# A change to a kernel

A Trainium2 kernel in raw Bass. Each change is traced through the code before it is run; then its result is given, and at the end why.

## The kernel

This version passes the check below. Parts that the changes do not touch are left out, as marked.

~~~python
from contextlib import ExitStack
import numpy as np
import concourse.bass as bass
# ... lines 4 to 9 stand in the diff
P = 128
N = 3125
E = 103125
D = 128
MUL = 32
HEADS = 4
C = D // HEADS
BUCKETS = -(-N // P)
NP = BUCKETS * P
TILES = -(-E // P)
EP = TILES * P
RUN = TILES
ITEMS = TILES + BUCKETS - 1
RING = 16
TURNS = -(-ITEMS // RING)
ITEMS_RUN = TURNS * RING
IBLK = -(-ITEMS_RUN // P)
IPAD = IBLK * P
# ... lines 28 to 30 left out
BIG = 1e30
FAR = float(1 << 20)
LN_EPS = 1e-5
CHUNKS = [(c, min(c + 512, NP)) for c in range(0, NP, 512)]
# ... lines 35 to 40 stand in the diff
        "lnbb", "ipb2", "pnw", "pnb", "tab2", "g1b", "g2b", "n1w", "n1b", "n2w", "n2b"]
def gnn_kernel(nc, io, out):
    with ExitStack() as ctx:
        def sb(name, shape, dt=F32):
            return ctx.enter_context(nc.sbuf_tensor(name, shape, dt))
        sems = {}
        def S(name):
            if name not in sems:
                sems[name] = ctx.enter_context(nc.semaphore(name))
            return sems[name]
        def dram(name, shape, dt=F32):
            return nc.dram_tensor(name, shape, dt).ap()
        ps = ctx.enter_context(nc.psum_tensor("ps", [P, 8 * 512], F32))
        acc = ps[:, 0:NP]
        side = ps[:, 7 * 512:8 * 512]
        W = sb("weights", [P, len(WEIGHTS) * P])
# ... lines 57 to 59 left out
        ident = w["ident"]
        wfc1 = sb("wfc1", [10, 100])
        att = sb("att", [P, 16])
        attw = sb("attw", [P, 8])
        ones = sb("ones", [P, 2 * P])
# ... lines 65 to 73 stand in the diff
        dloc = sb("dloc", [P, IPAD])
        srcI = sb("srcI", [P, IPAD], I32)
        src_scan = sb("src_scan", [P, RUN], I32)
# ... lines 77 to 84 stand in the diff
            return node[:, i * BUCKETS:(i + k) * BUCKETS]
        nodeid, cnt, rowptr, nextptr, deg, invdeg, has, dinv = (nd(i) for i in range(8))
        a8, aeloop8 = nd(8, 8), nd(16, 8)
        nodei = sb("nodei", [P, 3 * BUCKETS], I32)
        rowsel, end_i, start_i = (nodei[:, i * BUCKETS:(i + 1) * BUCKETS] for i in range(3))
        gat = sb("gat", [P, 24 * BUCKETS])
# ... lines 91 to 96 stand in the diff
        keepT = sb("keepT", [8, 2 * P])
        carry = hot[0:8, 0:P + 1]
# ... lines 99 to 113 stand in the diff
        pen_keep = big[:, 6 * SLOT:6 * SLOT + RUN]
# ... lines 115 to 119 left out
        sh_rows = edge[:, 0:IBLK * 512]
        shT = edge[:, 3 * NP:3 * NP + 4 * IPAD]
        after = 3 * NP + 4 * IPAD
# ... lines 123 to 128 left out
        edgew = rows[:, 0:4 * D]
# ... lines 130 to 141 stand in the diff
        def _(sp):
            def load(dst, src, sem="loads"):
                sp.dma_start(dst, src).then_inc(S(sem), 16)
# ... lines 145 to 148 left out
            load(V[:], io["vectors"])
# ... lines 150 to 156 stand in the diff
            sp.dma_start(rp_d[NP:NP + P].rearrange("(p b) -> p b", p=P), small[:, 0:1]).then_inc(S("rp_out"), 16)
# ... lines 158 to 162 left out
            for r in range(2):
                sp.dma_start(item_d[r].rearrange("(c p) -> p c", p=P),
                             item_i[:, r * IBLK:(r + 1) * IBLK]).then_inc(S("item_out"), 16)
# ... lines 166 to 168 left out
            sp.wait_ge(S("slots_free"), 1)
# ... lines 170 to 192 stand in the diff
            load(edgew[:, 2 * D:4 * D], io["att_edge"].to_broadcast([P, 2 * D]), "ew_in")
# ... lines 194 to 206 left out
            for g in range(2):
# ... lines 208 to 214 stand in the diff
                sp.wait_ge(S("run8_out"), 16)
# ... lines 216 to 225 left out
        def _(pool):
            pool.iota(iota[:], [[1, P]], base=0, channel_multiplier=0,
                      allow_small_or_imprecise_dtypes=True).then_inc(S("iotas"), 1)
            pool.iota(nodeid, [[P, BUCKETS]], base=0, channel_multiplier=1,
# ... lines 230 to 235 stand in the diff
            for b in range(BUCKETS):
                gather(G[2][:, b * P:(b + 1) * P].bitcast(I32), io["dst_rows"], rowsel[:, b:b + 1], "ptr_rows")
            pool.wait_ge(S("items_ready"), 1)
            for c in range(IBLK):
# ... lines 240 to 259 stand in the diff
                pool.wait_ge(S("asrc_out"), 16 * (g + 1))
# ... lines 261 to 275 left out
                pool.wait_ge(S("p_out"), 16 * (g + 1))
# ... lines 277 to 284 stand in the diff
                for a, b in CHUNKS:
                    for k, (wt, x) in enumerate(pairs):
                        last = pe.matmul(ps[:, a:b], wt, x[:, a:b], start=(k == 0), stop=(k == len(pairs) - 1))
                last.then_inc(S(sem), 1)
            def turn(x, sem):
                for b in range(BUCKETS):
                    last = pe.transpose(ps[:, b * P:(b + 1) * P], x[:, b * P:(b + 1) * P], ident)
                last.then_inc(S(sem), 1)
# ... lines 293 to 299 left out
            def norm(xs, n):
                avg = ones[:, 0:P] if len(xs) == 1 else ones[:, P:2 * P]
                dense([(avg, x) for x, _ in xs], "norm_mean")
                pe.wait_ge(S("norm_sq"), n)
                dense([(avg, q) for _, q in xs], "norm_var")
            def small_turn(n, k):
                pe.wait_ge(S("scan_last"), n)
# ... lines 307 to 327 stand in the diff
            pe.wait_ge(S("item_f32"), 1)
            for k in range(2):
                for c in range(IBLK):
                    last = pe.transpose(ps[:, k * 1024 + c * P:k * 1024 + (c + 1) * P],
# ... lines 332 to 370 stand in the diff
            def edge_w(i, k, u):
# ... lines 372 to 399 left out
            for u in range(3):
# ... lines 401 to 407 stand in the diff
            pe.wait_ge(S("layer_done"), 3)
            pe.matmul(side[:, 0:2], ones[:, 0:P], small[:, 16:18], start=True, stop=True).then_inc(S("tw_mean"), 1)
            pe.wait_ge(S("tw_sqs"), 1)
            pe.matmul(side[:, 8:11], ones[:, 0:P], small[:, 22:25], start=True, stop=True).then_inc(S("tw_moments"), 1)
# ... lines 412 to 464 left out
            for g in range(2):
# ... lines 466 to 468 left out
                for b in range(BUCKETS):
                    last = pe.matmul(side[:, b * 8:(b + 1) * 8], G[1][:, b * P:(b + 1) * P], att[:, 8 * g:8 * g + 8],
                                     start=True, stop=True, skip_group_check=True)
                last.then_inc(S("a8_ps"), 1)
                turn(G[1], "rowsT")
                pe.wait_ge(S("a8"), g + 1)
                small_turn(2 + 3 * g, 4)
# ... lines 476 to 485 stand in the diff
                norm([(G[0], G[2])], 6 + g)
            pe.wait_ge(S("norm_in"), 7)
            norm([(G[0], G[2])], 8)
            pe.wait_ge(S("layer_done"), 4)
            turn(G[0], "outT")
        @block.scalar
        def _(act):
            def norm(xs, n):
                act.wait_ge(S("norm_cent"), n)
                for x, q in xs:
                    last = nc.scalar.activation(q, x, ACT.Square)
                last.then_inc(S("norm_sq"), 1)
                act.wait_ge(S("norm_var"), n)
                nc.scalar.activation(xs[0][1], acc, ACT.Sqrt, bias=eps[:]).then_inc(S("norm_std"), 1)
            def rows_out(n):
                act.wait_ge(S("rowsT"), n)
                if n > 1:
                    act.wait_ge(S("table_out"), 16 * (n - 1))
# ... lines 504 to 522 stand in the diff
                    act.wait_ge(S("hid_ps"), i * RING + (u + RING + 1))
                    act.wait_ge(S("w_ps"), i * RING + (u + 1))
                    nc.scalar.activation(hid_ring[:, (u % 4) * P:(u % 4 + 1) * P],
                                         ps[0:100, (u % 2) * 512:(u % 2) * 512 + P], ACT.Silu,
                                         scale=float(1 / np.sqrt(10.0))).then_inc(S("silu"), 1)
# ... lines 528 to 530 left out
            act.sem_inc(S("tw_tanh"), 2)
            with act.Fori(0, ZTURNS) as i:
                for q in range(TW_STEPS):
                    act.wait_ge(S("tw2"), i * TW_STEPS + (q + TW_STEPS + 1))
                    act.wait_ge(S("tw3"), i + 1)
# ... lines 536 to 551 stand in the diff
                nc.scalar.activation(z, z, ACT.Exp).then_inc(S("prob"), 1)
                norm([(G[0], G[2])], 6 + g)
                act.wait_ge(S("elu_min"), g + 1)
# ... lines 555 to 561 stand in the diff
            vec = nc.vector
            count = [0]
            def link(ins):
                count[0] += 1
                ins.then_inc(S("dve_link"), 1)
                dve.wait_ge(S("dve_link"), count[0])
            def wide(a, k):
                return a.unsqueeze(2).to_broadcast([P, a.shape[1], k])
# ... lines 570 to 575 stand in the diff
            link(vec.memset(small[:, 0:1], float(E)))
# ... lines 577 to 609 left out
            vec.reciprocal(dinv, dinv).then_inc(S("nodevec_ready"), 1)
            th = thresh[:, 0:BUCKETS - 1]
            link(vec.tensor_copy(thresh_i[:], th))
# ... lines 613 to 618 stand in the diff
                                   wide(item_n, BUCKETS - 1), ALU.is_lt))
# ... lines 620 to 623 left out
            vec.tensor_copy(item_i[:, IBLK:2 * IBLK], item_t).then_inc(S("items_ready"), 1)
# ... lines 625 to 629 left out
            vec.tensor_tensor(cut(G[3][:, 0:IPAD], P), cut(G[3][:, 0:IPAD], P), wide(item_off, P),
                              ALU.subtract).then_inc(S("item_f32"), 1)
            dve.wait_ge(S("item_f32"), 1)
# ... lines 633 to 672 stand in the diff
                            weigh(i, i * RING + (u - HALF), u - HALF)
                        elif not first:
# ... lines 675 to 681 stand in the diff
                with dve.Fori(1, TURNS) as i:
                    turn_(i, False)
                for u in range(HALF):
                    weigh(TURNS - 1, TURNS * RING + u - HALF, u + HALF)
                passed(m)
            def norm(xs, n):
                dve.wait_ge(S("norm_mean"), n)
                for x, q in xs:
                    last = vec.tensor_tensor(x, x, acc, ALU.subtract)
                last.then_inc(S("norm_cent"), 1)
                dve.wait_ge(S("norm_std"), n)
# ... lines 693 to 725 stand in the diff
                y0, y1 = row[:, 0:MUL], cut(row[:, MUL:P], MUL)
# ... lines 727 to 730 left out
                tmp = mul_tmp[:, (u % 2) * 160:(u % 2 + 1) * 160]
# ... lines 732 to 738 stand in the diff
# ... lines 739 to 747 left out
            def add_up(i, k, u):
# ... lines 749 to 753 left out
                vec.tensor_tensor(dst, dst, cut(ps[:, o:o + 256], P), ALU.add).then_inc(S("summed"), 1)
# ... lines 755 to 761 stand in the diff
                        if not last:
# ... lines 763 to 765 left out
            dve.sem_inc(S("msg"), 2)
# ... lines 767 to 772 left out
            for u in range(HALF + 2):
# ... lines 774 to 787 stand in the diff
            w1b1, lnw = small[:, 20:22], small[:, 18:19]
            link(vec.tensor_tensor(w1b1, small[:, 16:18], side[:, 0:2], ALU.subtract))
            vec.tensor_tensor(small[:, 22:24], w1b1, w1b1[:, 0:1].to_broadcast([P, 2]), ALU.mult)
            vec.tensor_tensor(small[:, 24:25], w1b1[:, 1:2], w1b1[:, 1:2], ALU.mult).then_inc(S("tw_sqs"), 1)
# ... lines 792 to 852 left out
            for h in range(8):
                last = vec.tensor_tensor_scan(fill_v[:, :, h], keep[:], ae_v[:, :, h], 0.0, ALU.mult, ALU.add)
            link(last)
            across(fill_v, 8, False, ALU.mult, ALU.add, 0.0).then_inc(S("run8"), 1)
# ... lines 857 to 863 stand in the diff
            link(vec.tensor_copy(G[3], G[5]))
            vec.tensor_scalar(G[0], G[0], 0.0, 10.0, ALU.max, ALU.min).then_inc(S("gat_in"), 1)
            dve.wait_ge(S("aeloop_rows"), 16 * BUCKETS)
            link(vec.tensor_tensor(cut(aeloop8, 8), cut(aeloop8, 8), wide(invdeg, 8), ALU.mult))
            link(vec.tensor_tensor(cut(aeloop8, 8), cut(aeloop8, 8), wide(has, 8), ALU.mult))
            for g in range(2):
# ... lines 870 to 931 left out
# ... lines 932 to 938 stand in the diff
                dve.wait_ge(S("gatT"), g + 1)
                link(vec.scalar_tensor_tensor(G[0], acc, v[f"g{g + 1}b"], G[0], ALU.add, ALU.add))
                vec.tensor_scalar(G[0], G[0], 10.0, -10.0, ALU.min, ALU.max).then_inc(S("norm_in"), 1)
# ... lines 942 to 952 left out
            vec.tensor_tensor(G[0], G[0], G[3], ALU.add).then_inc(S("norm_in"), 1)
            norm([(G[0], G[2])], 8)
            dve.sem_inc(S("layer_done"), 1)
def layouts(x):
    def pad(a, *shape):
        out = np.zeros(shape, a.dtype)
        out[tuple(slice(0, n) for n in a.shape)] = a
        return out
# ... lines 961 to 973 left out
    split = [MUL + MUL * c + u for c in range(3)]
# ... lines 975 to 1006 left out
    for g in range(2):
        for j, name in enumerate(("src", "dst")):
# ... lines 1009 to 1015 stand in the diff
        "ea4_rows": pad(x["edge_attr_4"], EP, 4).reshape(TILES, 4 * P),
# ... lines 1017 to 1031 left out
    io = {k: nc.dram_tensor(f"in_{k}", a.shape, mybir.dt.from_np(a.dtype), kind="ExternalInput").ap()
          for k, a in arrays.items()}
# ... lines 1034 to 1037 left out
~~~

## The check

Each version is built for the chip and then run in the instruction-level simulator with its race detector on. The run must end, and the outputs must be finite and agree with the reference within bounds. A version can fail by a data race, a semaphore race, a deadlock, NaN or inf, wrong values, a read of memory that it has not written, or a refusal by the build. The simulator fills memory that was never written with NaN and refuses most reads of bytes that still belong to an earlier tile. The race detector takes semaphore waits and drains, with what follows from them, as order. Queue order serves between TensorE's matmuls and transposes, except in the row-tile case below; on another engine it does not order a compute instruction's write after an earlier compute instruction's read, whatever the distance. It also counts as data races, when nothing orders them, two engines on one PSUM bank and 32-partition quadrant, reads included; two matmuls from different row tiles of one tiling mode into one bank and quadrant; and two Pool instructions in which different Q7 cores both read or both write the same 16 partitions, the cores being counted from each operand's start partition. A wait on an engine's compute instruction covers its earlier compute instructions. Most reads of SBUF or PSUM bytes last written under another tensor's name are refused, padding included.

## Change 1, to the kernel above

~~~diff
--- before.py
+++ after.py
@@ -4,6 +4,9 @@
 from concourse import mybir
 F32 = mybir.dt.float32
 I32 = mybir.dt.int32
+BF16 = mybir.dt.bfloat16
+F16 = mybir.dt.float16
+F8 = mybir.dt.float8e4
 ALU = mybir.AluOpType
 ACT = mybir.ActivationFunctionType
 AX = mybir.AxisListType.X
@@ -35,6 +38,12 @@
 TW_COLS = 416
 TW_STEPS = ZR * P // TW_COLS
 SLOT = 3232
+MID = NP // 2
+CRING = 4
+MOST = 15
+CSPLIT = NP // 2
+PASSES = 6
+COUNTS = BUCKETS * NP // 4
 WEIGHTS = ["wn1", "ws1", "wn2", "ws2", "gcn0", "gcn1", "gcn2", "gcn3", "wy", "wsc", "wl2a", "wl2b",
            "walpha", "wfc2", "ipw1a", "ipw1b", "ipw2a", "ipw2b", "taw2", "gw0", "gw1", "ident"]
 VECS = ["bn1", "bs1", "bn2", "bs2", "gb0", "gb1", "gb2", "gb3", "ipb1a", "ipb1b", "lnwa", "lnwb", "lnba",
@@ -65,9 +74,10 @@
         zeros = sb("zeros", [1, P])
         iota = sb("iota", [P, P])
         eps = sb("eps", [P, 1])
-        big = sb("big", [P, 7 * SLOT])
+        mem = sb("mem", [P, 7 * SLOT + 20 * RUN])
+        big = mem[:, 0:7 * SLOT]
         G = [big[:, i * SLOT:i * SLOT + NP] for i in range(7)]
-        edge = sb("edge", [P, 20 * RUN])
+        edge = mem[:, 7 * SLOT:7 * SLOT + 20 * RUN]
         fillw = edge[:, 0:8 * RUN]
         ae = edge[:, 8 * RUN:16 * RUN]
         z = edge[:, 16 * RUN:20 * RUN]
@@ -77,8 +87,9 @@
         keep = sb("keep", [P, RUN])
         still = sb("still", [P, RUN])
         bk_row = sb("bk_row", [1, IPAD], I32)
-        rows = sb("rows", [P, RING * P])
-        hot = sb("hot", [P, RING * P])
+        rings = sb("rings", [P, 2 * RING * P])
+        rows = rings[:, 0:RING * P]
+        hot = rings[:, RING * P:2 * RING * P]
         idx_ring = sb("idx_ring", [P, 2 * ZR], I32)
         node = sb("node", [P, 24 * BUCKETS])
         def nd(i, k=1):
@@ -91,6 +102,8 @@
         zmax, sseg, ploop, rs = (gat[:, 4 * i * BUCKETS:4 * (i + 1) * BUCKETS] for i in range(4))
         am = gat[:, 16 * BUCKETS:24 * BUCKETS]
         small = sb("small", [P, 48])
+        over = gat[:, 0:BUCKETS + 1]
+        flag = sb("flag", [1, 1], I32)
         item_f, thresh = rows[:, 0:8 * IBLK], rows[:, P:P + BUCKETS]
         item_i = sb("item_i", [P, 2 * IBLK], I32)
         thresh_i = sb("thresh_i", [P, BUCKETS - 1], I32)
@@ -99,15 +112,27 @@
         carry_in = sb("carry_in", [P, 8])
         rp_d = dram("rp_d", [NP + P])
         item_d = dram("item_d", [2, IPAD], I32)
+        alt_tab = dram("alt_tab", [NP, D])
         nodevec_d = dram("nodevec_d", [2, NP])
-        tabs = [io["x_rows"]] + [dram(f"tab{i}", [NP, D]) for i in range(1, 9)]
+        tabs = [dram(f"tab{i}", [NP, D]) for i in range(3)]
         seg_d = dram("seg_d", [EP, 8])
         run8_d = dram("run8_d", [EP, 8])
         run4_d = [dram(f"run4_{i}", [EP, 4]) for i in range(4)]
         p_d = [dram(f"p_{i}", [EP, 4]) for i in range(2)]
         asrc_d = [dram(f"asrc_{i}", [NP, 4]) for i in range(2)]
         tw_d = dram("tw_d", [3, EP])
-        invdeg_bc, dinv_bc, attr_bc = G[0], G[1], G[1]
+        deg_bc, xT, attr_bc = G[0], G[1], G[5]
+        parts16 = [mem[:, 4 * SLOT + i * CSPLIT:4 * SLOT + (i + 1) * CSPLIT].bitcast(BF16) for i in range(3)]
+        rest = rings[:, 0:NP]
+        counts = mem[:, 7 * SLOT + 20 * RUN - COUNTS:7 * SLOT + 20 * RUN].bitcast(F8) \
+            .rearrange("p (s d) -> p s d", s=BUCKETS)
+        assert 4 * SLOT + 3 * CSPLIT <= 7 * SLOT + 20 * RUN - COUNTS
+        src_hot = mem[:, 2 * SLOT:2 * SLOT + CRING * CSPLIT].bitcast(BF16)
+        dst_hot = hot[:, 0:CRING * P // 2].bitcast(BF16)
+        node_iota = G[5]
+        node_iota16 = G[4][:, 0:CSPLIT].bitcast(F16)
+        src_f = G[4][:, CSPLIT:CSPLIT + IPAD]
+        over_junk = G[5][:, 0:CSPLIT].bitcast(BF16)
         tw_ring = big[0:3, 0:2 * ZR * P]
         tw_act, tw_th = G[2][:, 0:ZR * P], G[3][:, 0:ZR * P]
         run = big[:, 5 * SLOT:5 * SLOT + 4 * RUN]
@@ -130,12 +155,15 @@
         z_v, run_v = (a.rearrange("p (j h) -> p j h", h=4) for a in (z, run))
         fill_v, ae_v = (a.rearrange("p (j h) -> p j h", h=8) for a in (fillw, ae))
         t_time, t_tr, t_r, t_one, t_std, t_var = (fillw[:, i * RUN:(i + 1) * RUN] for i in range(6))
-        LOADS = 7
+        LOADS = 6
         HALF = RING // 2
         INV, INV2 = float(1 / np.sqrt(MUL)), float(1 / np.sqrt(2 * MUL))
         def hold(eng, sem, val):
             eng.wait_ge(sem, val)
             eng.sem_inc(S("holds"), 1)
+        def alt_flag(eng):
+            eng.wait_ge(S("flag"), 1)
+            return eng.value_load(flag[0:1, 0:1], min_val=0, max_val=1)
         ctx.enter_context(nc.allow_non_contiguous_dma(reason="small node-major arrays"))
         block = ctx.enter_context(nc.Block())
         @block.sync
@@ -150,7 +178,6 @@
             load(src_scan[:], io["src_rows"].rearrange("t e -> (t e)").rearrange("(p j) -> p j", p=P))
             load(wfc1[:], io["wfc1"])
             load(att[:], io["att"])
-            load(G[5], io["xT"])
             load(small[:, 16:20], io["ta_cols"])
             sp.wait_ge(S("rowptr_ready"), 1)
             sp.dma_start(rp_d[0:NP].rearrange("(b p) -> p b", p=P), rowptr).then_inc(S("rp_out"), 16)
@@ -170,23 +197,35 @@
             sp.dma_start(nodevec_d[0].rearrange("(b p) -> p b", p=P), invdeg).then_inc(S("nodevec_out"), 16)
             sp.dma_start(nodevec_d[1].rearrange("(b p) -> p b", p=P), dinv).then_inc(S("nodevec_out"), 16)
             sp.wait_ge(S("nodevec_out"), 32)
-            load(invdeg_bc, nodevec_d[0:1, :].to_broadcast([P, NP]), "nodevec_in")
-            load(dinv_bc, nodevec_d[1:2, :].to_broadcast([P, NP]), "nodevec_in")
+            load(deg_bc, nodevec_d[0:1, :].to_broadcast([P, NP]), "nodevec_in")
+            load(xT, io["xT"], "x_in")
             def store_table(i):
                 sp.wait_ge(S("table_rows"), i)
-                sp.dma_start(tabs[i].rearrange("(b p) f -> p b f", p=P),
+                sp.dma_start(tabs[i - 1].rearrange("(b p) f -> p b f", p=P),
                              G[4].rearrange("p (b f) -> p b f", f=D)).then_inc(S("table_out"), 16)
-            for i in range(1, 6):
-                store_table(i)
+            def alt_table(n):
+                sp.wait_ge(S("y"), n + 1)
+                sp.dma_start(alt_tab.rearrange("(b p) f -> p b f", p=P),
+                             G[2].rearrange("p (b f) -> p b f", f=D)).then_inc(S("alt_table_out"), 16)
+            alt = alt_flag(sp)
+            for n in range(2):
+                with sp.If(alt > 0):
+                    alt_table(n)
+            sp.wait_ge(S("agg"), 2)
+            load(deg_bc, nodevec_d[1:2, :].to_broadcast([P, NP]), "nodevec_in")
+            for n in range(2, PASSES):
+                with sp.If(alt > 0):
+                    alt_table(n)
             sp.wait_ge(S("layer_done"), 2)
+            load(deg_bc, nodevec_d[0:1, :].to_broadcast([P, NP]), "nodevec_in")
             load(attr_bc, io["attr"].to_broadcast([P, NP]), "attr_in")
-            store_table(6)
+            store_table(1)
             with sp.Fori(0, TURNS) as i:
                 for u in range(RING):
                     t = sp.value_load(item_d[1:2, bass.ds(i * RING + u, 1)], min_val=0, max_val=TILES - 1)
                     sp.wait_ge(S("hid_ps"), i * RING + (u + 1))
                     sp.dma_start(ea_ring[:, u * P:(u + 1) * P],
-                                 io["ea10T"][:, bass.ds(t * P, P)]).then_inc(S(f"ea_in{u}"), 16)
+                                 io["ea10T"][:, bass.ds(t * P, P)]).then_inc(S(f"ea_in{u // 4}"), 16)
             sp.wait_ge(S("layer_done"), 3)
             load(t_time, io["ew_jp"].rearrange("(p j) -> p j", p=P), "ew_in")
             load(edgew[:, 0:2 * D], io["edgew"], "ew_in")
@@ -208,7 +247,7 @@
                 sp.wait_ge(S("a8"), g + 1)
                 sp.dma_start(asrc_d[g].rearrange("(b p) h -> p b h", p=P),
                              a8.rearrange("p (b h) -> p b h", h=8)[:, :, 0:4]).then_inc(S("asrc_out"), 16)
-                store_table(7 + g)
+                store_table(2 + g)
                 sp.wait_ge(S("runmax"), g + 1)
                 sp.dma_start(run4_d[2 * g].rearrange("(p j) h -> p (j h)", p=P), run).then_inc(S("runmax_out"), 16)
                 sp.wait_ge(S("seg_out"), 16 * BUCKETS * (g + 1))
@@ -230,6 +269,8 @@
                       allow_small_or_imprecise_dtypes=True).then_inc(S("iotas"), 1)
             pool.iota(item_f[:, 0:IBLK], [[P, IBLK]], base=0, channel_multiplier=1,
                       allow_small_or_imprecise_dtypes=True).then_inc(S("iotas"), 1)
+            pool.iota(node_iota, [[1, NP]], base=-MID, channel_multiplier=0,
+                      allow_small_or_imprecise_dtypes=True).then_inc(S("node_iota"), 1)
             def gather(dst, table, index, sem):
                 pool.indirect_dma_start(dst, None, table, bass.IndirectOffsetOnAxis(index, 0)).then_inc(S(sem), 16)
             pool.wait_ge(S("rowsel_ready"), 1)
@@ -240,20 +281,28 @@
                 ix = item_i[:, IBLK + c:IBLK + c + 1]
                 gather(G[3][:, c * P:(c + 1) * P].bitcast(I32), io["dst_rows"], ix, "item_rows")
                 gather(G[4][:, c * P:(c + 1) * P].bitcast(I32), io["src_rows"], ix, "item_rows")
-                gather(sh_rows[:, c * 512:(c + 1) * 512], io["ea4_rows"], ix, "sh_rows")
-            def gather_pass(n, table):
+            def gather_pass(n, table, pre=""):
                 with pool.Fori(0, TURNS) as i:
                     for u in range(RING):
                         if u % HALF == 0:
-                            hold(pool, S("idx_ready"), i * 2 + (2 * n * TURNS + u // HALF + 1))
-                        gather(rows[:, u * P:(u + 1) * P], table, idx_ring[:, u:u + 1], f"row_in{u}")
+                            hold(pool, S(pre + "idx_ready"), i * 2 + (2 * n * TURNS + u // HALF + 1))
+                        gather(rows[:, u * P:(u + 1) * P], table, idx_ring[:, u:u + 1], f"row_in{u // 2}")
             def node_gather(dst, table, sem, width):
                 for b in range(BUCKETS):
                     gather(dst[:, b * width:(b + 1) * width], table, end_i[:, b:b + 1], sem)
-            for n in range(7):
-                if n:
-                    pool.wait_ge(S("table_out"), 16 * n)
-                gather_pass(n, tabs[n])
+            alt = alt_flag(pool)
+            for n in range(PASSES):
+                with pool.If(alt > 0):
+                    pool.wait_ge(S("alt_table_out"), 16 * (n + 1))
+                    gather_pass(n, alt_tab, "alt_")
+                with pool.Else():
+                    for u in range(RING // 2):
+                        pool.sem_inc(S(f"row_in{u}"), 32 * TURNS)
+            pool.wait_ge(S("layer_done"), 2)
+            for c in range(IBLK):
+                gather(sh_rows[:, c * 512:(c + 1) * 512], io["ea4_rows"], item_i[:, IBLK + c:IBLK + c + 1], "sh_rows")
+            pool.wait_ge(S("table_out"), 16)
+            gather_pass(0, tabs[0])
             pool.wait_ge(S("run8_out"), 16)
             node_gather(aeloop8, run8_d, "aeloop_rows", 8)
             for g in range(2):
@@ -277,8 +326,8 @@
                 for c in range(IBLK):
                     gather(prob_rows[:, c * 512:(c + 1) * 512], p_d[g].rearrange("(t e) h -> t (e h)", e=P),
                            item_i[:, IBLK + c:IBLK + c + 1], "prob_rows")
-                pool.wait_ge(S("table_out"), 16 * (7 + g))
-                gather_pass(7 + g, tabs[7 + g])
+                pool.wait_ge(S("table_out"), 16 * (2 + g))
+                gather_pass(1 + g, tabs[1 + g])
         @block.tensor
         def _(pe):
             def dense(pairs, sem):
@@ -307,21 +356,49 @@
                 pe.transpose(side[0:k, 0:P], small[:, 32:32 + k], ident).then_inc(S("scan_lastT"), 1)
                 pe.wait_ge(S("scan_carry"), n)
                 pe.transpose(side[:, 256:256 + k], carry[0:k, 0:P], ident[0:k, 0:k]).then_inc(S("scan_carryT"), 1)
-            def gather_pass(n, m, by_node=False):
-                for k in range(7):
-                    pe.matmul(ps[:, k * 512:(k + 1) * 512], zeros[:], W[0:1, 0:512], start=True, stop=False,
-                              skip_group_check=True)
+            def gather_pass(n, m, by_node=False, pre=""):
+                clear()
                 with pe.Fori(0, TURNS) as i:
                     for u in range(RING):
                         b = pe.value_load(bk_row[0:1, bass.ds(i * RING + u, 1)], min_val=0, max_val=BUCKETS - 1)
-                        if not by_node:
-                            pe.wait_ge(S(f"row_in{u}"), i * 16 + 16 * (n * TURNS + 1))
-                        pe.wait_ge(S("item_ready"), i * RING + (m * ITEMS_RUN + u + 1))
+                        if not by_node and u % 2 == 0:
+                            pe.wait_ge(S(f"row_in{u // 2}"), i * 32 + 32 * ((n if pre else PASSES + n) * TURNS + 1))
+                        pe.wait_ge(S(pre + "item_ready"), i * RING + (m * ITEMS_RUN + u + 1))
                         one, row = hot[:, u * P:(u + 1) * P], rows[:, u * P:(u + 1) * P]
                         lhs, rhs = (one, row) if by_node else (row, one)
                         pe.matmul(ps[:, bass.ds(b * P, P)], lhs, rhs, start=False, stop=False,
-                                  skip_group_check=True).then_inc(S("item_done"), 1)
+                                  skip_group_check=True).then_inc(S(pre + "item_done"), 1)
+            def clear():
+                for k in range(7):
+                    last = pe.matmul(ps[:, k * 512:(k + 1) * 512], zeros[:], W[0:1, 0:512], start=True, stop=False,
+                                     skip_group_check=True)
+                return last
+            def count_edges():
+                clear()
+                with pe.Fori(0, ITEMS_RUN // CRING) as i:
+                    for u in range(CRING):
+                        b = pe.value_load(bk_row[0:1, bass.ds(i * CRING + u, 1)], min_val=0, max_val=BUCKETS - 1)
+                        pe.wait_ge(S("count_zeroed"), b + 1)
+                        pe.wait_ge(S("count_ready"), i * CRING + (u + 1))
+                        for k in range(BUCKETS):
+                            last = pe.matmul(ps[:, k * P:(k + 1) * P], src_hot[:, u * NP + k * P:u * NP + (k + 1) * P],
+                                             dst_hot[:, u * P:(u + 1) * P], start=False, stop=False,
+                                             skip_group_check=True)
+                        last.then_inc(S("count_done"), 1)
+            def sum_rows(n, alt):
+                with pe.If(alt > 0):
+                    pe.wait_ge(S("y"), n + 1)
+                    gather_pass(n, n, pre="alt_")
+                with pe.Else():
+                    for part, sem in ((0, "high_part"), (1, "middle_part"), (2, "low_part")):
+                        pe.wait_ge(S(sem), n + 1)
+                        for k in range(BUCKETS):
+                            for a, b in CHUNKS:
+                                pe.matmul(ps[:, a:b], parts16[part][:, k * P:(k + 1) * P], counts[:, k, a:b],
+                                          start=(part == 0 and k == 0), stop=False, skip_group_check=True)
             pe.sem_inc(S("item_done"), RING)
+            pe.sem_inc(S("alt_item_done"), RING)
+            pe.sem_inc(S("count_done"), CRING)
             pe.wait_ge(S("loads"), 16 * LOADS)
             pe.wait_ge(S("keep_last"), 1)
             pe.transpose(side[0:8, 0:P], small[:, 32:40], ident).then_inc(S("keepT_ps"), 1)
@@ -332,39 +409,48 @@
                                         G[3 + k][:, c * P:(c + 1) * P], ident)
             last.then_inc(S("itemsT"), 1)
             pe.wait_ge(S("itemsT_used"), 1)
+            pe.wait_ge(S("item_in"), 16)
+            count_edges()
+            pe.wait_ge(S("over"), 1)
+            pe.matmul(side[:, 0:1], ones[:, 0:P], over[:, BUCKETS:BUCKETS + 1], start=True, stop=True).then_inc(S("over_ps"), 1)
+            alt = alt_flag(pe)
+            pe.wait_ge(S("x_in"), 16)
+            for n in range(2):
+                turn(G[3] if n else xT, "y_ps")
+                sum_rows(n, alt)
+                pe.sem_inc(S("agg_ps"), 1)
+                pe.wait_ge(S("agg"), n + 1)
+                dense([(w[f"wn{n + 1}"], G[2]), (w[f"ws{n + 1}"], G[3] if n else xT)], "lin")
+                if n == 0:
+                    pe.wait_ge(S("hid"), 1)
+            pe.wait_ge(S("norm_in"), 1)
+            norm([(xT, G[2])], 1)
+            for k in range(4):
+                pe.wait_ge(S("conv_in"), k + 1)
+                for b in range(BUCKETS):
+                    last = pe.matmul(ps[:, b * P:(b + 1) * P], (G[3] if k else xT)[:, b * P:(b + 1) * P], w[f"gcn{k}"],
+                                     start=True, stop=True, skip_group_check=True)
+                last.then_inc(S("y_ps"), 1)
+                sum_rows(2 + k, alt)
+                for b in range(BUCKETS):
+                    last = pe.matmul(ps[:, b * P:(b + 1) * P], G[2][:, b * P:(b + 1) * P], ident, start=False,
+                                     stop=(b == BUCKETS - 1), skip_group_check=True)
+                last.then_inc(S("agg_ps"), 1)
+            pe.wait_ge(S("norm_in"), 2)
+            norm([(xT, G[2])], 2)
+            pe.wait_ge(S("conv_in"), 5)
+            dense([(w["wsc"], xT)], "lin")
+            pe.wait_ge(S("scaled"), 1)
+            dense([(w["wy"], xT)], "lin")
+            pe.wait_ge(S("scaled"), 2)
+            turn(G[2], "rowsT")
+            pe.wait_ge(S("table_rows"), 1)
             pe.wait_ge(S("sh_rows"), 16 * IBLK)
             item_turn(sh_rows, "shT_ps")
             pe.wait_ge(S("shT"), 1)
-            pe.wait_ge(S("item_in"), 16)
-            gather_pass(0, 0)
-            pe.wait_ge(S("agg"), 1)
-            dense([(w["wn1"], G[2]), (w["ws1"], G[5])], "lin")
-            pe.wait_ge(S("hid"), 1)
-            turn(G[3], "rowsT")
-            pe.wait_ge(S("table_rows"), 1)
-            gather_pass(1, 1)
-            pe.wait_ge(S("agg"), 2)
-            dense([(w["wn2"], G[2]), (w["ws2"], G[3])], "lin")
-            pe.wait_ge(S("norm_in"), 1)
-            norm([(G[5], G[2])], 1)
-            for k in range(4):
-                pe.wait_ge(S("conv_in"), k + 1)
-                dense([(w[f"gcn{k}"], G[3] if k else G[5])], "lin")
-                pe.wait_ge(S("scaled"), k + 1)
-                turn(G[2], "rowsT")
-                pe.wait_ge(S("table_rows"), 2 + k)
-                gather_pass(2 + k, 2 + k)
-            pe.wait_ge(S("norm_in"), 2)
-            norm([(G[5], G[2])], 2)
-            pe.wait_ge(S("conv_in"), 5)
-            dense([(w["wsc"], G[5])], "lin")
-            pe.wait_ge(S("scaled"), 5)
-            dense([(w["wy"], G[5])], "lin")
-            pe.wait_ge(S("scaled"), 6)
-            turn(G[2], "rowsT")
-            pe.wait_ge(S("table_rows"), 6)
             def hidden(i, k, u):
-                pe.wait_ge(S(f"ea_in{u}"), i * 16 + 16)
+                if u % 4 == 0:
+                    pe.wait_ge(S(f"ea_in{u // 4}"), i * 64 + 64)
                 pe.wait_ge(S("silu"), k + 1)
                 pe.matmul(ps[0:100, (u % 2) * 512:(u % 2) * 512 + P], wfc1[:], ea_ring[:, u * P:(u + 1) * P],
                           start=True, stop=True).then_inc(S("hid_ps"), 1)
@@ -401,7 +487,7 @@
                 item_step(TURNS, u, [x for x in parts if x[1] > u])
             pe.wait_ge(S("agg"), 3)
             dense([(w["walpha"], accA)], "lin")
-            pe.wait_ge(S("scaled"), 7)
+            pe.wait_ge(S("scaled"), 3)
             dense([(w["wl2a"], accA), (w["wl2b"], accB)], "lin")
             pe.wait_ge(S("norm_in"), 3)
             norm([(G[5], G[2])], 3)
@@ -476,10 +562,10 @@
                 small_turn(3 + 3 * g, 8)
                 small_turn(4 + 3 * g, 4)
                 pe.wait_ge(S("prob_rows"), 16 * IBLK * (g + 1))
-                pe.wait_ge(S("table_rows"), 7 + g)
+                pe.wait_ge(S("table_rows"), 2 + g)
                 item_turn(prob_rows, "pT_ps")
                 pe.wait_ge(S("pT"), g + 1)
-                gather_pass(7 + g, 6 + g, by_node=True)
+                gather_pass(1 + g, g, by_node=True)
                 pe.wait_ge(S("gat_rows"), g + 1)
                 turn(G[2], "gatT")
                 pe.wait_ge(S("norm_in"), 5 + g)
@@ -504,19 +590,49 @@
                 nc.scalar.copy(G[4], acc).then_inc(S("table_rows"), 1)
             act.wait_ge(S("deg"), 1)
             nc.scalar.activation(dinv, deg, ACT.Sqrt, bias=1.0).then_inc(S("sqrt_deg"), 1)
+            act.sem_inc(S("count_zeroed"), 1)
+            act.wait_ge(S("items_ready"), 1)
+            for b in range(BUCKETS):
+                if b < BUCKETS - 1:
+                    last_item = act.value_load(thresh_i[0:1, b:b + 1], min_val=0, max_val=ITEMS)
+                    hold(act, S("count_done"), last_item + (CRING + 1))
+                else:
+                    act.wait_ge(S("count_done"), ITEMS_RUN + CRING)
+                column = counts[:, :, b * P:(b + 1) * P]
+                nc.scalar.activation(column, acc.rearrange("p (s d) -> p s d", d=P), ACT.Copy,
+                                     saturate=True).then_inc(S("count_copied"), 1)
+                act.wait_ge(S("count_copied"), b + 1)
+                nc.scalar.activation(acc, acc, ACT.Copy, scale=0.0).then_inc(S("count_zeroed"), 1)
+                if b:
+                    act.wait_ge(S("over_seen"), b)
+                nc.scalar.activation(over_junk.rearrange("p (s d) -> p s d", d=P), column, ACT.Relu, bias=small[:, 1:2],
+                                     accum_out=over[:, b:b + 1]).then_inc(S("over_seen"), 1)
+            alt = alt_flag(act)
+            def split(n):
+                with act.If(alt > 0):
+                    act.sem_inc(S("holds"), 1)
+                with act.Else():
+                    act.wait_ge(S("y"), n + 1)
+                    nc.scalar.copy(parts16[0], G[2]).then_inc(S("high_part"), 1)
+                    act.wait_ge(S("rest"), n + 1)
+                    nc.scalar.copy(parts16[1], rest).then_inc(S("middle_part"), 1)
             act.wait_ge(S("bias"), 1)
-            act.wait_ge(S("lin"), 1)
-            nc.scalar.activation(G[3], acc, ACT.Relu, bias=v["bn1"]).then_inc(S("hid"), 1)
-            rows_out(1)
-            norm([(G[5], G[2])], 1)
+            for n in range(2):
+                act.wait_ge(S("y_ps"), n + 1)
+                nc.scalar.copy(G[2], acc).then_inc(S("y"), 1)
+                split(n)
+                if n == 0:
+                    act.wait_ge(S("lin"), 1)
+                    nc.scalar.activation(G[3], acc, ACT.Relu, bias=v["bn1"]).then_inc(S("hid"), 1)
+            norm([(xT, G[2])], 1)
             for k in range(4):
-                rows_out(2 + k)
+                split(2 + k)
                 if k < 3:
                     act.wait_ge(S("agg_conv"), k + 1)
                     nc.scalar.activation(G[3], G[2], ACT.Identity if k == 1 else ACT.Relu,
                                          bias=v[f"gb{k}"]).then_inc(S("conv_in"), 1)
-            norm([(G[5], G[2])], 2)
-            rows_out(6)
+            norm([(xT, G[2])], 2)
+            rows_out(1)
             act.sem_inc(S("silu"), 2)
             with act.Fori(0, TURNS) as i:
                 for u in range(RING):
@@ -536,16 +652,16 @@
                     nc.scalar.activation(tw_th[:, q * TW_COLS:(q + 1) * TW_COLS],
                                          ps[:, (2 + q % 2) * 512:(2 + q % 2) * 512 + TW_COLS],
                                          ACT.Tanh, bias=v["tab2"]).then_inc(S("tw_tanh"), 1)
-            act.wait_ge(S("lin"), 11)
+            act.wait_ge(S("lin"), 7)
             nc.scalar.activation(G[0], acc, ACT.Relu, bias=v["ipb1a"]).then_inc(S("ip_hid"), 1)
-            act.wait_ge(S("lin"), 12)
+            act.wait_ge(S("lin"), 8)
             nc.scalar.activation(G[1], acc, ACT.Relu, bias=v["ipb1b"]).then_inc(S("ip_hid"), 1)
             norm([(G[0], G[2]), (G[1], G[3])], 4)
             norm([(G[0], G[2])], 5)
             for g in range(2):
-                act.wait_ge(S("lin"), 14 + g)
+                act.wait_ge(S("lin"), 10 + g)
                 nc.scalar.copy(G[1], acc).then_inc(S("gat_hT"), 1)
-                rows_out(7 + g)
+                rows_out(2 + g)
                 act.wait_ge(S("lp"), g + 1)
                 nc.scalar.activation(ploop, ploop, ACT.Exp).then_inc(S("ploop"), 1)
                 act.wait_ge(S("alpha"), g + 1)
@@ -555,7 +671,7 @@
                 nc.scalar.activation(G[2], G[2], ACT.Exp).then_inc(S("elu_exp"), 1)
             norm([(G[0], G[2])], 8)
             act.wait_ge(S("outT"), 1)
-            act.wait_ge(S("table_out"), 16 * 8)
+            act.wait_ge(S("table_out"), 16 * 3)
             nc.scalar.copy(G[4], acc).then_inc(S("out_rows"), 1)
         @block.vector
         def _(dve):
@@ -570,6 +686,7 @@
             def cut(a, k):
                 return a.rearrange("p (a b) -> p a b", b=k)
             vec.memset(zeros[:], 0.0)
+            vec.memset(small[:, 1:2], -float(MOST))
             vec.memset(ones[:, 0:P], 1.0 / P)
             vec.memset(ones[:, P:2 * P], 0.5 / P)
             vec.memset(eps[:], LN_EPS)
@@ -613,6 +730,7 @@
             link(vec.tensor_scalar(thresh_i[:], thresh_i[:], 7, None, ALU.arith_shift_right))
             link(vec.tensor_copy(th, thresh_i[:]))
             link(vec.tensor_tensor(th, th, iota[:, 0:BUCKETS - 1], ALU.add))
+            link(vec.tensor_copy(thresh_i[:], th))
             item_n, item_b, item_t, item_off = (item_f[:, i * IBLK:(i + 1) * IBLK] for i in range(4))
             past = cut(hot[:, 0:IBLK * (BUCKETS - 1)], BUCKETS - 1)
             link(vec.tensor_tensor(past, th.unsqueeze(1).to_broadcast([P, IBLK, BUCKETS - 1]),
@@ -633,40 +751,61 @@
             dve.sem_inc(S("slots_free"), 1)
             dve.wait_ge(S("itemsT"), 1)
             vec.tensor_copy(dloc[:], ps[:, 0:IPAD])
+            vec.tensor_scalar(src_f, ps[:, 1024:1024 + IPAD], float(MID), None, ALU.subtract)
             vec.tensor_copy(srcI[:], ps[:, 1024:1024 + IPAD]).then_inc(S("itemsT_used"), 1)
+            dve.wait_ge(S("itemsT_used"), 1)
+            dve.wait_ge(S("node_iota"), 1)
+            link(vec.tensor_copy(node_iota16, node_iota))
+            with dve.Fori(0, ITEMS_RUN // CRING) as i:
+                for u in range(CRING):
+                    dve.wait_ge(S("count_done"), i * CRING + (u + 1))
+                    vec.tensor_scalar(src_hot[:, u * NP:(u + 1) * NP], node_iota16,
+                                      src_f[:, bass.ds(i * CRING + u, 1)], None, ALU.is_equal)
+                    vec.tensor_scalar(dst_hot[:, u * P:(u + 1) * P], iota[:], dloc[:, bass.ds(i * CRING + u, 1)], None,
+                                      ALU.is_equal).then_inc(S("count_ready"), 1)
+            dve.wait_ge(S("over_seen"), BUCKETS)
+            vec.tensor_reduce(over[:, BUCKETS:BUCKETS + 1], over[:, 0:BUCKETS], AX, ALU.add).then_inc(S("over"), 1)
+            dve.wait_ge(S("over_ps"), 1)
+            vec.tensor_scalar(flag[:], side[0:1, 0:1], 0.0, None, ALU.is_gt).then_inc(S("flag"), 1)
+            alt = alt_flag(dve)
             def item_columns(dst, sem, n):
                 vec.tensor_copy(dst.rearrange("p (c k h) -> p c h k", c=IBLK, h=4),
                                 ps[:, 0:4 * IPAD].rearrange("p (c h k) -> p c h k", c=IBLK, h=4)).then_inc(S(sem), 1)
                 dve.wait_ge(S(sem), n)
-            dve.wait_ge(S("shT_ps"), 1)
-            item_columns(shT, "shT", 1)
             dve.wait_ge(S("loads"), 16 * LOADS)
             link(vec.tensor_scalar(w["wfc2"], w["wfc2"], 0.1, None, ALU.mult))
             link(vec.tensor_scalar(w["wfc2"][:, MUL:2 * MUL], w["wfc2"][:, MUL:2 * MUL], float(1 / np.sqrt(3.0)),
                                    None, ALU.mult))
             link(vec.tensor_tensor(v["bn2"], v["bn2"], v["bs2"], ALU.add))
             vec.tensor_tensor(v["bn1"], v["bn1"], v["bs1"], ALU.add).then_inc(S("bias"), 1)
-            def indices(n, i, u):
-                vec.tensor_copy(idx_ring[:, u:u + HALF], srcI[:, bass.ds(i * RING + u, HALF)]).then_inc(S("idx_ready"), 1)
+            def indices(i, u, pre=""):
+                vec.tensor_copy(idx_ring[:, u:u + HALF],
+                                srcI[:, bass.ds(i * RING + u, HALF)]).then_inc(S(pre + "idx_ready"), 1)
             def one_hot(i, u):
                 return vec.tensor_scalar(hot[:, u * P:(u + 1) * P], iota[:], dloc[:, bass.ds(i * RING + u, 1)], None,
                                          ALU.is_equal)
             def passed(m):
                 dve.wait_ge(S("item_done"), RING + (m + 1) * ITEMS_RUN)
-            def gather_pass(n, m):
-                with dve.Fori(0, TURNS) as i:
-                    for u in range(RING):
-                        if u % HALF == 0:
-                            hold(dve, S("item_done"), i * RING + (m * ITEMS_RUN + u + HALF))
-                            indices(n, i, u)
-                        one_hot(i, u).then_inc(S("item_ready"), 1)
-                passed(m)
+            def sum_rows(n):
+                with dve.If(alt > 0):
+                    with dve.Fori(0, TURNS) as i:
+                        for u in range(RING):
+                            if u % HALF == 0:
+                                hold(dve, S("alt_item_done"), i * RING + (n * ITEMS_RUN + u + HALF))
+                                indices(i, u, "alt_")
+                            one_hot(i, u).then_inc(S("alt_item_ready"), 1)
+                with dve.Else():
+                    dve.wait_ge(S("high_part"), n + 1)
+                    vec.tensor_tensor(rest, G[2], parts16[0], ALU.subtract).then_inc(S("rest"), 1)
+                    dve.wait_ge(S("middle_part"), n + 1)
+                    vec.tensor_tensor(parts16[2], rest, parts16[1], ALU.subtract).then_inc(S("low_part"), 1)
+                dve.wait_ge(S("agg_ps"), n + 1)
             def weighted_pass(n, m):
                 def turn_(i, first):
                     for u in range(RING + (HALF if i is TURNS else 0)):
                         if i is not TURNS and u % HALF == 0:
                             hold(dve, S("item_done"), i * RING + (m * ITEMS_RUN + u + HALF))
-                            indices(n, i, u)
+                            indices(i, u)
                         if i is not TURNS:
                             one_hot(i, u)
                         if u >= HALF:
@@ -675,7 +814,8 @@
                             weigh(i - 1, i * RING + (u - HALF), u + HALF)
                 def weigh(i, k, u):
                     row = rows[:, u * P:(u + 1) * P]
-                    dve.wait_ge(S(f"row_in{u}"), i * 16 + 16 * (n * TURNS + 1))
+                    if u % 2 == 0:
+                        dve.wait_ge(S(f"row_in{u // 2}"), i * 32 + 32 * ((PASSES + n) * TURNS + 1))
                     vec.tensor_tensor(cut(row, C), cut(row, C), wide(pT[:, bass.ds(k * 4, 4)], C),
                                       ALU.mult).then_inc(S("item_ready"), 1)
                 turn_(0, True)
@@ -693,33 +833,34 @@
                 link(vec.reciprocal(xs[0][1], xs[0][1]))
                 for x, q in xs:
                     link(vec.tensor_tensor(x, x, xs[0][1], ALU.mult))
-            gather_pass(0, 0)
-            dve.wait_ge(S("nodevec_in"), 32)
-            vec.tensor_tensor(G[2], acc, invdeg_bc, ALU.mult).then_inc(S("agg"), 1)
-            gather_pass(1, 1)
-            vec.tensor_tensor(G[2], acc, invdeg_bc, ALU.mult).then_inc(S("agg"), 1)
+            dve.wait_ge(S("nodevec_in"), 16)
+            for n in range(2):
+                sum_rows(n)
+                vec.tensor_tensor(G[2], acc, deg_bc, ALU.mult).then_inc(S("agg"), 1)
             dve.wait_ge(S("lin"), 2)
-            vec.scalar_tensor_tensor(G[5], acc, v["bn2"], G[5], ALU.add, ALU.add).then_inc(S("norm_in"), 1)
-            norm([(G[5], G[2])], 1)
+            vec.scalar_tensor_tensor(xT, acc, v["bn2"], xT, ALU.add, ALU.add).then_inc(S("norm_in"), 1)
+            norm([(xT, G[2])], 1)
             dve.sem_inc(S("layer_done"), 1)
             dve.sem_inc(S("conv_in"), 1)
+            dve.wait_ge(S("nodevec_in"), 32)
             for k in range(4):
-                dve.wait_ge(S("lin"), 3 + k)
-                vec.tensor_tensor(G[2], acc, dinv_bc, ALU.mult).then_inc(S("scaled"), 1)
-                dve.wait_ge(S("scaled"), k + 1)
-                gather_pass(2 + k, 2 + k)
-                link(vec.tensor_tensor(G[2], acc, G[2], ALU.add))
-                vec.tensor_tensor(G[2], G[2], dinv_bc, ALU.mult).then_inc(S("agg_conv"), 1)
+                dve.wait_ge(S("y_ps"), 3 + k)
+                vec.tensor_tensor(cut(G[2], P), cut(acc, P), wide(dinv, P), ALU.mult).then_inc(S("y"), 1)
+                sum_rows(2 + k)
+                vec.tensor_tensor(G[2], acc, deg_bc, ALU.mult).then_inc(S("agg_conv"), 1)
             dve.wait_ge(S("agg_conv"), 4)
-            vec.scalar_tensor_tensor(G[5], G[2], v["gb3"], G[5], ALU.add, ALU.add).then_inc(S("norm_in"), 1)
-            norm([(G[5], G[2])], 2)
+            vec.scalar_tensor_tensor(xT, G[2], v["gb3"], xT, ALU.add, ALU.add).then_inc(S("norm_in"), 1)
+            norm([(xT, G[2])], 2)
             dve.sem_inc(S("layer_done"), 1)
             dve.sem_inc(S("conv_in"), 1)
+            dve.wait_ge(S("nodevec_in"), 48)
             dve.wait_ge(S("attr_in"), 16)
-            dve.wait_ge(S("lin"), 7)
+            dve.wait_ge(S("lin"), 3)
             vec.scalar_tensor_tensor(scT, acc, INV, attr_bc, ALU.mult, ALU.mult).then_inc(S("scaled"), 1)
-            dve.wait_ge(S("lin"), 8)
+            dve.wait_ge(S("lin"), 4)
             vec.scalar_tensor_tensor(G[2], acc, INV, attr_bc, ALU.mult, ALU.mult).then_inc(S("scaled"), 1)
+            dve.wait_ge(S("shT_ps"), 1)
+            item_columns(shT, "shT", 1)
             link(vec.memset(accAB, 0.0))
             def messages(i, k, u):
                 row = rows[:, u * P:(u + 1) * P]
@@ -732,7 +873,8 @@
                 dot, t01, d = cut(tmp[:, 0:96], MUL), tmp[:, 96:128], tmp[:, 128:160]
                 sh0 = shT[:, bass.ds(k * 4, 1)]
                 sh1 = wide(shT[:, bass.ds(k * 4 + 1, 3)], MUL)
-                dve.wait_ge(S(f"row_in{u}"), i * 16 + 16 * (6 * TURNS + 1))
+                if u % 2 == 0:
+                    dve.wait_ge(S(f"row_in{u // 2}"), i * 32 + 32 * (PASSES * TURNS + 1))
                 vec.tensor_tensor(dot, y1, sh1, ALU.mult).then_inc(S("prod"), 1)
                 dve.wait_ge(S("w_ps"), k + 5)
                 vec.tensor_tensor(t01, w01, y0, ALU.mult).then_inc(S("prod"), 1)
@@ -755,7 +897,7 @@
             def l2_step(i, u, first=False, last=False):
                 if not last:
                     if u % HALF == 0:
-                        indices(6, i, u)
+                        indices(i, u)
                     one_hot(i, u)
                 for part, lag in ((messages, HALF), (add_up, HALF + 2)):
                     if u >= lag:
@@ -774,14 +916,14 @@
                 l2_step(TURNS, u, last=True)
             dve.wait_ge(S("summed"), ITEMS_RUN + 4)
             vec.tensor_tensor(accAB.rearrange("p (h n) -> p h n", h=2), accAB.rearrange("p (h n) -> p h n", h=2),
-                              invdeg_bc.unsqueeze(1).to_broadcast([P, 2, NP]), ALU.mult).then_inc(S("agg"), 1)
-            dve.wait_ge(S("lin"), 9)
+                              deg_bc.unsqueeze(1).to_broadcast([P, 2, NP]), ALU.mult).then_inc(S("agg"), 1)
+            dve.wait_ge(S("lin"), 5)
             vec.scalar_tensor_tensor(G[2], acc, INV2, attr_bc, ALU.mult, ALU.mult).then_inc(S("scaled"), 1)
-            dve.wait_ge(S("lin"), 10)
+            dve.wait_ge(S("lin"), 6)
             link(vec.scalar_tensor_tensor(G[3], acc, INV2, attr_bc, ALU.mult, ALU.mult))
             link(vec.tensor_tensor(G[3], G[3], G[2], ALU.mult))
             link(vec.tensor_tensor(G[3], G[3], scT, ALU.add))
-            vec.tensor_tensor(G[5], G[5], G[3], ALU.add).then_inc(S("norm_in"), 1)
+            vec.tensor_tensor(G[5], xT, G[3], ALU.add).then_inc(S("norm_in"), 1)
             norm([(G[5], G[2])], 3)
             dve.sem_inc(S("layer_done"), 1)
             dve.wait_ge(S("tw_mean"), 1)
@@ -857,7 +999,7 @@
             norm([(G[0], G[2]), (G[1], G[3])], 4)
             vec.tensor_scalar(G[0], G[0], v["lnwa"], v["lnba"], ALU.mult, ALU.add)
             vec.tensor_scalar(G[1], G[1], v["lnwb"], v["lnbb"], ALU.mult, ALU.add).then_inc(S("ip_norm"), 1)
-            dve.wait_ge(S("lin"), 13)
+            dve.wait_ge(S("lin"), 9)
             vec.tensor_scalar(G[0], acc, v["ipb2"], None, ALU.add).then_inc(S("norm_in"), 1)
             norm([(G[0], G[2])], 5)
             link(vec.tensor_scalar(G[0], G[0], v["pnw"], v["pnb"], ALU.mult, ALU.add))
@@ -932,7 +1074,7 @@
                 link(vec.reciprocal(rs, sseg))
                 dve.wait_ge(S("pT_ps"), g + 1)
                 item_columns(pT, "pT", g + 1)
-                weighted_pass(7 + g, 6 + g)
+                weighted_pass(1 + g, g)
                 link(vec.tensor_tensor(cut(G[2], C), cut(G[4], C), wide(ploop, C), ALU.mult))
                 link(vec.tensor_tensor(G[2], G[2], acc, ALU.add))
                 vec.tensor_tensor(cut(G[2], C), cut(G[2], C), wide(rs, C), ALU.mult).then_inc(S("gat_rows"), 1)
@@ -1009,7 +1151,6 @@
             for h in range(HEADS):
                 att[h * C:(h + 1) * C, 8 * g + 4 * j + h] = x[f"L3_gnn_g{g + 1}_att_{name}"][h]
     return {
-        "x_rows": pad(x["x"], NP, D),
         "xT": pad(x["x"], NP, D).T,
         "dst_ext": dst, "dst_rows": dst[1:].reshape(TILES, P), "dst_first": dst[1::P],
         "src_rows": src.reshape(TILES, P),
~~~

### Trace

1. Hunks in order.
- New dtypes; constants MID = 1600, CRING = 4, MOST = 15, CSPLIT = 1600, PASSES = 6, COUNTS = 25·3200/4 = 20000.
- `big` and `edge` become views of `mem`; `rows` and `hot` views of `rings`.
- `over` (in `gat`), `flag`, `alt_tab`; `tabs` shrinks to 3; views `parts16`, `rest`, `counts` (fp8), `src_hot`, `dst_hot`, `node_iota`, `node_iota16`, `src_f`, `over_junk`; xT moves to G[1].
- LOADS 7 → 6; `alt_flag`.
- SP: `deg_bc` loaded three times on `nodevec_in`; `ea_in` is now shared by four slots.
- Pool: new iota; `row_in` is now shared by two slots; alt passes under If/Else; `sh_rows` gathers move later.
- PE: `clear`, `count_edges`, `sum_rows`; layers 1 and 2 rewritten; counts renumbered.
- ACT: count copy loop, `split`; `lin` and `table_out` renumbered.
- DVE: one-hot loop, flag, `sum_rows`; `shT` moved; renumbering.
- `x_rows` dropped.

2. Sizes. BUCKETS = 25, NP = 3200, TILES = RUN = 806, ITEMS = 830, TURNS = 52, ITEMS_RUN = 832, IBLK = 7, IPAD = 896. `mem` has 22624 + 16120 = 38744 columns, the same as the two old tensors, so growth is only `flag`. `counts` is [18744, 38744). `parts16` is [12928, 17728), and the assert holds. `src_hot` is [6464, 12864), over G[2] and G[3]. G[4] = [12928, 16128): `node_iota16` up to 14528, `src_f` up to 15424. G[5] = [16160, 19360); `over_junk` ends at 17760, below `counts`.

3. Does `node_iota` collide with `counts`? G[5] overlaps `counts` in [18744, 19360). DVE waits on `node_iota`, copies it under `link`, then raises `count_ready`; PE's `count_done` follows, and ACT writes `counts` only after it. Ordered. G[5] is no longer loaded at the start, so nothing precedes the iota there in the printed lines.

4. Do `src_f` and `src_hot` overwrite G[3] and G[4] too early? PE's transposes of them raise `itemsT`, which DVE waits on first. The copies out of PSUM end in `itemsT_used`, which DVE now waits on itself and PE waits on before `clear()`.

5. Count ring. `count_done` starts at 4. Item 0: DVE waits ≥ 1, writes slot 0, `count_ready` = 1; PE waits for 1, then `count_done` = 5. Item 4 waits ≥ 5, that is item 0 done, before reusing slot 0. Item 831 waits ≥ 832, item 827 done. The final value is 836, ACT's last wait `ITEMS_RUN + CRING`.

6. Bucket hand-over. The printed `past` comparison counts thresholds below `item_n`, so `thresh_i[b]` is the last item of bucket b. ACT holds for `last_item + 5`, met when that item is done. PE's first item of bucket b+1 waits `count_zeroed` ≥ b + 2, raised by the zeroing activation, which follows `count_copied`. The zeroing leaves PE's written-bits set, so later matmuls add onto 0. The second write of `thresh_i` is linked and precedes `items_ready`. For b = 24, ACT zeroes `acc`, then `over_seen` reaches 25, covering it, and DVE's `over` releases PE into bank 7 and the later `turn`.

7. Relu check. It reads `column` after `count_copied`; `over_junk` rewrites are ordered by `over_seen`. The bias `small[:, 1:2]` is a memset followed by a linked memset. A count above 15 for one node pair is improbable with 103125 edges on 3125 nodes, so `flag` = 0 and the Else arms run. Whether the builder accepts `saturate=True` or a bf16 × fp8 matmul: the Trainium skill does not say.

8. Layer 1, Else arms. PE turns xT, `y_ps` = 1; ACT copies to G[2], `y` = 1, waits on its own `y`, writes `parts16[0]`; DVE writes `rest`; ACT `parts16[1]`; DVE `parts16[2]`. PE's `start=True` matmuls wait `high_part`, which follows the copy out of `acc`.

9. How is the end of that accumulation signalled? The lines are `sum_rows(n, alt)` then `pe.sem_inc(S("agg_ps"), 1)`. The matmuls in the Else arm carry no `then_inc`. The Trainium skill, page "PSUM — Partial Sum Buffer", states that semaphore operations run on the sequencer, which waits only for earlier instructions to be dispatched, so such an increment is no completion signal. DVE then does `dve.wait_ge(S("agg_ps"), n + 1)` and `vec.tensor_tensor(G[2], acc, deg_bc, ALU.mult)`, reading banks 0–6. Its other knowledge of PE is `high_part` and `middle_part`, which reach back only to `y_ps` = 1, before those 525 matmuls. The removed `passed(m)` waited on `item_done`, attached to the matmuls themselves; that edge is gone. No drain is printed between `sum_rows` and the `sem_inc`. The DVE read of `acc` is unordered against PE's writes to the same banks, at n = 0, on every schedule. The alt arm has the same gap.

10. Layer 2. `agg_ps` is attached to the last identity matmul, so that read is ordered. Values 3–6 match `n + 1` for n = 2–5. `nodevec_in` 32 is issued after `agg` ≥ 2, which follows the last invdeg read; 48 after `layer_done` ≥ 2.

11. Shared `ea_in`. SP issues slot u of trip i after `hid_ps` ≥ 16i + u + 1, and PE waits `ea_in{u//4}` ≥ 64i + 64, all four DMAs. The old per-slot ring implies a preset of 16 on `hid_ps`; its line is left out. With it, slot 3 of trip 1 needs item 3 done, which needs no later DMA. Slot 0 of trip 1 needs item 0 done, which is after PE passed the wait for 64, so no fifth increment can meet it.

12. Shared `row_in`. The Else arm adds 32·52 per pass to each of 8 semaphores, giving 32·6·52 = 9984 before the first real pass. DVE's wait is 32i + 32(6·52 + 1) = 10016 at i = 0, both gathers of the pair. A pair lies inside one half of 8, which one `idx_ready` releases. The sequencer increments precede the gathers on Pool, and a DMA cannot be issued before them.

13. Renumbering. `lin`: layer 1 gives 1, 2; wsc 3, wy 4, walpha 5, wl2 6; later waits drop by 4 alike. `scaled` gives 1, 2, 3. `table_out` ends at 48. `rows_out(1)` writes G[4] after layer 2, when `parts16` is dead. `sh_rows` and `attr_bc` overwrite `counts` only after `layer_done` ≥ 2; that is a `dve.sem_inc` after linked instructions downstream of the last count matmul. `item_done` in weighted passes uses m = g, from the preset 16; whether the l2 loop raises it lies in omitted lines.

14. Weighing. The certain fault is step 9: a bare sequencer increment stands in for completion of the `sum_rows` matmuls, met in the first layer-1 aggregation. The counting phase before it closes on its printed waits. A build refusal of the fp8 operands or `saturate` remains possible but is not shown by any line. The forecast is a data race on `acc` between PE's matmuls and DVE's multiply.

Verdict before the run: it fails with a data race (chance of passing: 14 in 100).

### Result

The version failed with a data race.

~~~text
PsumBankConflict: PSUM bank conflict (core 0): DVE READ(ps) and the earlier PE WRITE(ps) both use PSUM bank 0, partitions 0-31, and nothing orders them: the earlier instruction is PE instruction #21367 and engine DVE is only synchronized with PE instructions through #20848.
Prior Instruction I-3381 :  PE Matmult out=[dt.float32@ps_set:[[4096, 128], [1, 512]]] in=[dt.float8e4@mem_set+151776:[[154976, 128], [1, 512]], dt.bfloat16@mem_set+35328:[[77488, 128], [1, 128]]] start_tensor_calc=False stop_tensor_calc=False tile_size=(128, 128) tile_position=(0, 0) 
Current Instruction I-11470 : DVE TensorTensor wait:S[agg_ps]>=1 out=[dt.float32@mem_set+6464:[[38744, 128], [1, 3200]]] in=[dt.float32@ps_set:[[4096, 128], [1, 3200]], dt.float32@mem_set:[[38744, 128], [1, 3200]]] op=AluOpType.mult  update:S[agg]++1
~~~

## Trying a fix

Step 9 found this: DVE instruction I-11470, released by `S[agg_ps]>=1`, reads bank 0 knowing PE only through #20848, while matmul #21367 (I-3381) is later. The Else arm needs the increment on its last matmul; the alternative arm needs DVE to count `alt_item_done`.

~~~diff
--- before.py
+++ after.py
@@ -390,4 +390,6 @@
                     pe.wait_ge(S("y"), n + 1)
                     gather_pass(n, n, pre="alt_")
+                    if n < 2:
+                        pe.sem_inc(S("agg_ps"), 1)
                 with pe.Else():
                     for part, sem in ((0, "high_part"), (1, "middle_part"), (2, "low_part")):
@@ -395,6 +397,8 @@
                         for k in range(BUCKETS):
                             for a, b in CHUNKS:
-                                pe.matmul(ps[:, a:b], parts16[part][:, k * P:(k + 1) * P], counts[:, k, a:b],
-                                          start=(part == 0 and k == 0), stop=False, skip_group_check=True)
+                                last = pe.matmul(ps[:, a:b], parts16[part][:, k * P:(k + 1) * P], counts[:, k, a:b],
+                                                 start=(part == 0 and k == 0), stop=False, skip_group_check=True)
+                    if n < 2:
+                        last.then_inc(S("agg_ps"), 1)
             pe.sem_inc(S("item_done"), RING)
             pe.sem_inc(S("alt_item_done"), RING)
@@ -419,5 +423,4 @@
                 turn(G[3] if n else xT, "y_ps")
                 sum_rows(n, alt)
-                pe.sem_inc(S("agg_ps"), 1)
                 pe.wait_ge(S("agg"), n + 1)
                 dense([(w[f"wn{n + 1}"], G[2]), (w[f"ws{n + 1}"], G[3] if n else xT)], "lin")
@@ -795,4 +798,5 @@
                                 indices(i, u, "alt_")
                             one_hot(i, u).then_inc(S("alt_item_ready"), 1)
+                    dve.wait_ge(S("alt_item_done"), RING + (n + 1) * ITEMS_RUN)
                 with dve.Else():
                     dve.wait_ge(S("high_part"), n + 1)
~~~

The last of the 525 matmuls now raises `agg_ps`, so its wait covers every write of `acc`. The alternative arm waits for 16 + 832(n + 1), that is the preset of 16 and 832(n + 1) attached increments. Each pass still raises `agg_ps` once, and passes 2 to 5 keep the identity matmul. No space is added. A later fault in the renumbered phases, hidden until now by this early stop, is the main risk; the printed counts agree, so passing is likelier than not. Chance of passing: 76 in 100.

The patched version stopped with an error in the simulator.

~~~text
RuntimeError: Attempt to update semaphore #155 row_in0 in software dma but it must start at 0 and instead its value is 9984
~~~

### A second try, on top of the first

The first fault is gone: the run no longer reports bank 0, and a fault that it hid now shows. A software DMA needs its semaphore at 0 at first use, but `row_in0` holds 9984. The number is 6 passes times `32 * TURNS` = 1664, added by Pool's Else arm, a line of the change; the first real gather follows it. All eight `row_in` semaphores have the same slip. A repair must let real passes count from 0 while the alternative passes keep their own counts. Separate `alt_row_in` semaphores supply that. Four slots share one, so four plus four replace eight and the total stays. Each group lies inside one HALF of 8, released by one index increment, and adds 64 per turn.

~~~diff
--- before.py
+++ after.py
@@ -287,5 +287,5 @@
                         if u % HALF == 0:
                             hold(pool, S(pre + "idx_ready"), i * 2 + (2 * n * TURNS + u // HALF + 1))
-                        gather(rows[:, u * P:(u + 1) * P], table, idx_ring[:, u:u + 1], f"row_in{u // 2}")
+                        gather(rows[:, u * P:(u + 1) * P], table, idx_ring[:, u:u + 1], f"{pre}row_in{u // 4}")
             def node_gather(dst, table, sem, width):
                 for b in range(BUCKETS):
@@ -296,7 +296,4 @@
                     pool.wait_ge(S("alt_table_out"), 16 * (n + 1))
                     gather_pass(n, alt_tab, "alt_")
-                with pool.Else():
-                    for u in range(RING // 2):
-                        pool.sem_inc(S(f"row_in{u}"), 32 * TURNS)
             pool.wait_ge(S("layer_done"), 2)
             for c in range(IBLK):
@@ -362,6 +359,6 @@
                     for u in range(RING):
                         b = pe.value_load(bk_row[0:1, bass.ds(i * RING + u, 1)], min_val=0, max_val=BUCKETS - 1)
-                        if not by_node and u % 2 == 0:
-                            pe.wait_ge(S(f"row_in{u // 2}"), i * 32 + 32 * ((n if pre else PASSES + n) * TURNS + 1))
+                        if not by_node and u % 4 == 0:
+                            pe.wait_ge(S(f"{pre}row_in{u // 4}"), i * 64 + 64 * (n * TURNS + 1))
                         pe.wait_ge(S(pre + "item_ready"), i * RING + (m * ITEMS_RUN + u + 1))
                         one, row = hot[:, u * P:(u + 1) * P], rows[:, u * P:(u + 1) * P]
@@ -819,6 +816,6 @@
                 def weigh(i, k, u):
                     row = rows[:, u * P:(u + 1) * P]
-                    if u % 2 == 0:
-                        dve.wait_ge(S(f"row_in{u // 2}"), i * 32 + 32 * ((PASSES + n) * TURNS + 1))
+                    if u % 4 == 0:
+                        dve.wait_ge(S(f"row_in{u // 4}"), i * 64 + 64 * (n * TURNS + 1))
                     vec.tensor_tensor(cut(row, C), cut(row, C), wide(pT[:, bass.ds(k * 4, 4)], C),
                                       ALU.mult).then_inc(S("item_ready"), 1)
@@ -878,6 +875,6 @@
                 sh0 = shT[:, bass.ds(k * 4, 1)]
                 sh1 = wide(shT[:, bass.ds(k * 4 + 1, 3)], MUL)
-                if u % 2 == 0:
-                    dve.wait_ge(S(f"row_in{u // 2}"), i * 32 + 32 * (PASSES * TURNS + 1))
+                if u % 4 == 0:
+                    dve.wait_ge(S(f"row_in{u // 4}"), i * 64 + 64)
                 vec.tensor_tensor(dot, y1, sh1, ALU.mult).then_inc(S("prod"), 1)
                 dve.wait_ge(S("w_ps"), k + 5)
~~~

No sequencer increment now precedes the gathers, so each `row_in` starts at 0. The three real passes end at 64 * 156 = 9984, and their waits start at 64, 3392 and 6720. Refilling a half follows the use of all its slots, so no next-turn increment can satisfy an earlier wait. The semaphore total is unchanged. Left-out lines and the later phases, not yet reached by a run, are the remaining risk; passing is likelier than not. Chance of passing: 77 in 100.

The patched version passed the check.

The pass confirms both patches together on the path with `flag` = 0; nothing ran on a chip. They cure both faults. The alternative arms, with `alt_row_in` and the `alt_item_done` wait, were not run. In passes 2 to 5 that wait adds no order, since the identity matmul after the pass already raises `agg_ps`. With one semaphore for four gathers, a pair now also waits for the neighbouring pair.

## Why change 1 failed

The rule comes from the Trainium skill, page "PSUM — Partial Sum Buffer": a semaphore operation on the sequencer waits only for earlier instructions to be dispatched, so it signals no completion. In the first kernel `passed(m)` protected this read, by waiting on `item_done`, which the matmuls raised themselves. By that page a chip could be harmed too, with partial sums read and a `PSUM_COLLISION` possible (not run).

The second fault has its own rule, from the Trainium skill, page "DMA: Bandwidth & Descriptors": a semaphore used by a DMA must be 0 at its first DMA use. Before the change each `row_in` was raised by the gathers alone. The Else arm preset them to stand in for skipped gathers, which matched the later waits but broke this rule.

The trace in hindsight. Step 9 decided the first failure, by the right cause.

The first result settles step 7's doubts: the build took `saturate=True` and the bf16 × fp8 matmul, and the fp8 operand in the message shows that the Else arm ran. The counting phase of steps 3 to 6 raised no earlier report.

Step 12 computed the preset of 9984 rightly and found the waits consistent with it. It did not ask whether a software DMA may begin on a semaphore that is not at 0, and the second run stopped there. Step 14, which names a build refusal as the remaining risk, misses this too.

Step 9's remark on the alt arm follows from the code, not from a run. Step 11 rested on an inferred `hid_ps` preset, which ACT's printed wait for `u + RING + 1` supports, and step 13 on left-out lines for `item_done`. The patched version ran through these phases to the end and passed.

To carry over. When a change replaces the matmul loop that fills PSUM, check that the semaphore its reader waits on is raised by `then_inc` on the last matmul, or on a matmul or drain after it. A bare `pe.sem_inc` after the loop orders nothing against those matmuls. When a skipped arm makes up its counts with `sem_inc`, check also that each semaphore that a software DMA raises is at 0 at its first DMA use.
